# A change to a kernel

A Trainium2 kernel in raw Bass. Each change is traced through the code before it is run; then its result is given, and at the end why.

## The inputs

From the reference program:

~~~python
kernel_name = 'mk_prb_d1_jaxref_r4_de8ee5'
~~~

The reference program's inputs, by name, type and shape:

~~~text
L0_attn_X: float32 [8, 512, 256]
L0_attn_Wq: float32 [16, 256, 128]
L0_attn_bq: float32 [16, 128]
L0_attn_Wk: float32 [16, 256, 128]
L0_attn_bk: float32 [16, 128]
L0_attn_Wv: float32 [16, 256, 64]
L0_attn_bv: float32 [16, 64]
L0_attn_Wo: float32 [1024, 256]
L0_attn_bo: float32 [256]
L0_attn_gamma: float32 [256]
L0_attn_beta: float32 [256]
L0_attn_lam: float32 []
L0_ffn_switch_w: float32 [256, 8]
L0_ffn_switch_b: float32 [8]
L0_ffn_w1: float32 [8, 256, 1024]
L0_ffn_b1: float32 [8, 1024]
L0_ffn_w2: float32 [8, 1024, 256]
L0_ffn_b2: float32 [8, 256]
~~~

## The kernel

This version passes the check below. Parts that the changes do not touch are left out, as marked.

~~~python
from contextlib import ExitStack
import concourse.bass as bass
from concourse import mybir
F32 = mybir.dt.float32
F32R = mybir.dt.float32r
I32 = mybir.dt.int32
U32 = mybir.dt.uint32
ALU = mybir.AluOpType
ACT = mybir.ActivationFunctionType
AXX = mybir.AxisListType.X
P, LOG_P = 128, 7
B, S, E = 8, 512, 256
H, D = 16, 64
T = B * S
NT = T // P
KT = E // P
EPS = 1e-5
SCALE = float(D) ** -0.5
OUT_SCALE = 1.0 - 0.8
NE, F = 8, 1024
FT = F // P
FFN_TILE = 256
FFN_TILES = (T + NE * (FFN_TILE - 1)) // FFN_TILE
SLOTS = FFN_TILES * FFN_TILE
FS = FFN_TILE // P
MAXT = T // FFN_TILE
PAIRS = H // 2
QT = S // P
# ... lines 29 to 37 left out
MOMENT_STEPS, RECIPROCAL_STEP = 9, 5
def moments_first(nc, step, stats, mom):
    v = nc.vector
    mean, dif, ve, rec = (mom[:, k, :] for k in (0, 2, 3, 4))
    v.tensor_tensor(mean, stats[:, :, 1], stats[:, :, 4], ALU.add)
    v.tensor_tensor(dif, stats[:, :, 1], stats[:, :, 4], ALU.subtract)
    step(v.tensor_tensor(ve, stats[:, :, 2], stats[:, :, 5], ALU.add))
    v.tensor_scalar(mean, mean, 0.5, None, ALU.mult)
    v.tensor_scalar(dif, dif, 0.5, None, ALU.mult)
    step(v.tensor_scalar(ve, ve, 1.0 / E, EPS, ALU.mult, ALU.add))
    step(v.tensor_tensor(dif, dif, dif, ALU.mult))
    step(v.tensor_tensor(ve, ve, dif, ALU.add))
    step(v.reciprocal(rec, ve))
def moments_second(nc, dve, step, mom, s_root, roots):
    v = nc.vector
    rstd, dif, ve, root = (mom[:, k, :] for k in (1, 2, 3, 5))
    dve.wait_ge(s_root, roots)
    step(v.tensor_tensor(dif, root, root, ALU.mult))
    step(v.tensor_tensor(dif, dif, ve, ALU.mult))
    step(v.tensor_scalar(dif, dif, -0.5, 1.5, ALU.mult, ALU.add))
    step(v.tensor_tensor(rstd, root, dif, ALU.mult))
GROUP = 2 * P
GROUPS = T // GROUP
TURNS = ((0, 2), (2, 9), (9, 16))
# ... lines 62 to 68 left out
FIRST_SHIFT = MOMENT_STEPS + 1
def front_stage(nc, ins, wp_d, xn_d, oW_d, oP_d, consts, slot_u, prob, tile_expert, token, ahead, s_ost):
    with ExitStack() as ctx:
        def sb(name, shape, dt=F32):
            return ctx.enter_context(nc.sbuf_tensor(name, shape, dt))
        def ps(name, shape):
            return ctx.enter_context(nc.psum_tensor(name, shape, F32))
        def sem(name):
            return ctx.enter_context(nc.semaphore(name))
# ... lines 78 to 114 left out
        moment_tiles, (ex,) = then([(f"stats{i}", [P, c, 6], F32) for i, c in enumerate(counts)]
                                + [(f"mom{i}", [P, 7, c], F32) for i, c in enumerate(counts)],
                                [("e", [P, EX, 2, S], F32)])
        stats, mom = moment_tiles[0:len(TURNS)], moment_tiles[len(TURNS):]
# ... lines 119 to 121 left out
        (xin,), pTs = then([("xin", [P, NT, E], F32)],
# ... lines 123 to 127 left out
        tiles, tile_end, base = sb("tiles", [P, NE]), sb("tile_end", [P, NE]), sb("base", [P, NE])
# ... lines 129 to 136 left out
        s_const, s_sw, s_bias = sem("n_const"), sem("n_sw"), sem("n_bias")
        s_x = [sem(f"n_x{n}") for n in range(GROUPS)]
        s_xst, s_stat, s_m, s_root, s_xn = sem("n_xst"), sem("n_stat"), sem("n_mom"), sem("n_root"), sem("n_xn")
        s_xnd = sem("n_xnd")
        s_xtr, s_xT, s_swhi, s_swlo = sem("n_xtr"), sem("n_xT"), sem("n_swhi"), sem("n_swlo")
        s_raw, s_rawv = [sem(f"w_raw{a}") for a in range(2)], [sem(f"w_rawv{a}") for a in range(2)]
        s_wvhi, s_wvlo = sem("w_vhi"), sem("w_vlo")
        s_wqs = sem("w_qs")
        s_wqhi, s_wqlo, s_wst = sem("w_qhi"), sem("w_qlo"), [sem(f"w_st{j}") for j in range(2)]
        s_ones, s_slots, s_hot, s_table, s_token, s_hot_dve = (sem(f"r_{x}") for x in ("ones", "slots", "hot", "table", "token", "hot_dve"))
        s_marks = sem("r_marks")
        s_lg, s_rd, s_re, s_rank, s_route = sem("r_lg"), sem("r_dve"), sem("r_exp"), sem("r_rank"), sem("r_route")
        s_w, s_wv = [sem(f"a_w{j}") for j in range(2)], [sem(f"a_wv{a}") for a in range(2)]
        s_dup = [[sem(f"a_dup{j}{u}") for u in range(2)] for j in range(2)]
        s_xhi, s_xlo = sem("a_xhi"), sem("a_xlo")
        s_proj, s_hi, s_lo, s_vp, s_v = sem("a_proj"), sem("a_hi"), sem("a_lo"), sem("a_vp"), sem("a_v")
        s_score, s_max, s_exp = sem("a_score"), sem("a_max"), sem("a_exp")
        s_rec, s_e2, s_comb = sem("a_rec"), sem("a_e2"), sem("a_comb")
        s_tr, s_pT, s_pv, s_ohi, s_o = sem("a_tr"), sem("a_pT"), sem("a_pv"), sem("a_ohi"), sem("a_o")
        s_lam, s_bq = sem("a_lam"), sem("a_bq")
# ... lines 157 to 181 left out
        def one_hot(engine, c, s_done):
            engine.tensor_scalar(low_hot_of(c), marks[:, 0:P], line[:, c:c + 1], None, ALU.is_equal)
            engine.tensor_scalar(high_hot[:, c, :], marks[:, P:P + SC], column[:, c:c + 1],
                                 consts[:, C_TOKEN + c:C_TOKEN + c + 1], ALU.is_equal, ALU.mult).then_inc(s_done, 1)
# ... lines 186 to 205 left out
        def normed(n):
            if n in ACT_GROUPS:
                return s_xn, 2 * ACT_GROUPS.index(n) + 2
            return s_xnd, 2 * DVE_GROUPS.index(n) + 2
# ... lines 210 to 214 left out
        def _(sp):
# ... lines 216 to 284 left out
            for n in range(9, GROUPS):
# ... lines 286 to 333 left out
        def _(pool):
            def split_x(quarter):
# ... lines 336 to 342 left out
                nc.gpsimd.tensor_tensor(xl[:, :, quarter * P:(quarter + 1) * P], x, hi.bitcast(F32), ALU.subtract
                                        ).then_inc(s_xlo, 1)
            def low_v(pair):
                pool.wait_ge(s_wvhi, pair + 1)
                nc.gpsimd.tensor_tensor(wv_of(pair, 1), wv_of(pair, 1, wv_raw), wv_of(pair, 0).bitcast(F32),
                                        ALU.subtract).then_inc(s_wvlo, 1)
            def store_xn(n):
                pool.wait_ge(*normed(n))
                pool.dma_start(xn_v[n], xin[:, 2 * n:2 * n + 2, :]).then_inc(s_xst, 16)
            def low_qk(pair, half):
                pool.wait_ge(s_wqhi, 2 * pair + half + 1)
                j, a, b = pair % 2, half * HALF, (half + 1) * HALF
                nc.gpsimd.tensor_tensor(w[j][:, 1, a:b], raw[j][:, a:b], w[j][:, 0, a:b].bitcast(F32),
                                        ALU.subtract).then_inc(s_wqlo, 1)
            for e in range(NE):
                last_op = nc.gpsimd.memset(weight[:, e:e + 1], float(NE - e))
            last_op.then_inc(s_ones, 1)
            low_qk(0, 0)
            pool.wait_ge(s_xhi, 1)
            nc.gpsimd.tensor_tensor(xl[:, :, 0:S], xT[:, :, 0:S], xh[0][:, :, :].bitcast(F32), ALU.subtract
# ... lines 363 to 366 left out
            nc.gpsimd.tensor_tensor(wv[0][:, 1, :, 2 * P:WVC], sw[:, :, :], wv[0][:, 0, :, 2 * P:WVC].bitcast(F32),
                                    ALU.subtract).then_inc(s_swlo, 1)
# ... lines 369 to 373 left out
            for n in range(7, GROUPS):
                store_xn(n)
            for g in range(STEPS):
# ... lines 377 to 382 left out
                nc.gpsimd.tensor_scalar(e2, e2, rrec[:, g % 4, 1:2], lam[:, 0:1], ALU.mult, ALU.mult).then_inc(s_e2, 1)
# ... lines 384 to 407 left out
            for s in range(FS):
                ahead.gather(pool, 1, s)
        @block.scalar
        def _(act):
# ... lines 412 to 426 left out
            def root(i):
                act.wait_ge(s_m, FIRST_SHIFT * i + RECIPROCAL_STEP)
                nc.scalar.activation(mom[i][:, 5, :], mom[i][:, 4, :], ACT.Sqrt).then_inc(s_root, 1)
            def normalise(n):
                i = turn_of(n)
                act.wait_ge(s_m, FIRST_SHIFT * (i + 1))
                for s in range(2):
                    c = 2 * (n - TURNS[i][0]) + s
                    tile = xin[:, 2 * n + s, :]
                    nc.scalar.activation(tile, tile, ACT.Identity, bias=mom[i][:, 6, c:c + 1],
                                         scale=mom[i][:, 1, c:c + 1]).then_inc(s_xn, 1)
# ... lines 438 to 451 left out
            def copy_pT(g):
                pair, st = g // TPP, g % TPP
                act.wait_ge(s_tr, g + 1)
                if g == 0:
                    act.wait_ge(s_xst, 16 * GROUPS)
# ... lines 457 to 468 left out
            root(0)
# ... lines 470 to 481 left out
            root(1)
# ... lines 483 to 494 left out
            root(2)
# ... lines 496 to 505 left out
            for n in range(11, GROUPS):
                evacuate(n)
            for g in range(STEPS):
# ... lines 509 to 516 left out
                for m in range(2):
# ... lines 518 to 524 left out
                    nc.scalar.activation(ex[:, g % EX, m, :], p_score[g % 2][:, m, :], ACT.Exp,
                                         bias=nmax[:, g % 2, m:m + 1],
                                         accum_out=rsum[:, g % 4, m:m + 1]).then_inc(s_exp, 1)
# ... lines 528 to 563 left out
        def _(dve):
            vec = nc.vector
            done = {i: 0 for i in range(len(TURNS))}
            def step_of(i):
                def step(ins_):
                    done[i] += 1
                    ins_.then_inc(s_m, 1)
                    dve.wait_ge(s_m, FIRST_SHIFT * i + done[i])
                return step
            def statistics(i):
                a, b = TURNS[i]
                for n in range(a, b):
                    dve.wait_ge(s_x[n], 16)
                    for s in range(2):
                        vec.bn_stats(stats[i][:, 2 * (n - a) + s, :], xin[:, 2 * n + s, :]).then_inc(s_stat, 1)
                dve.wait_ge(s_stat, 2 * b)
                moments_first(nc, step_of(i), stats[i], mom[i])
            def shift_and_scale(i):
                step = step_of(i)
                moments_second(nc, dve, step, mom[i], s_root, i + 1)
                step(vec.scalar_tensor_tensor(out=mom[i][:, 6, :], in0=mom[i][:, 0, :], scalar=-1.0,
                                              in1=mom[i][:, 1, :], op0=ALU.mult, op1=ALU.mult))
            def normalise(n):
                i = turn_of(n)
                for s in range(2):
                    c = 2 * (n - TURNS[i][0]) + s
                    tile = xin[:, 2 * n + s, :]
                    vec.tensor_scalar(tile, tile, mom[i][:, 0, c:c + 1], mom[i][:, 1, c:c + 1],
                                      ALU.subtract, ALU.mult).then_inc(s_xnd, 1)
            def routing():
                done = [0]
                def step(ins_):
                    done[0] += 1
                    ins_.then_inc(s_rd, 1)
                def ready():
                    dve.wait_ge(s_rd, done[0])
                dve.wait_ge(s_lg, NT)
                step(vec.tensor_reduce(col[:, :], lg[:, :, :], AXX, ALU.max))
                yield
                ready()
                step(vec.tensor_tensor(lg[:, :, :], lg[:, :, :], col[:, :].unsqueeze(2).to_broadcast(tne),
                                       ALU.subtract))
# ... lines 606 to 610 left out
                step(vec.tensor_reduce(den[:, :], exr[:, :, :], AXX, ALU.add))
                yield
                ready()
                step(vec.reciprocal(prob[:, :], den[:, :]))
                yield
                dve.wait_ge(s_ones, 2)
                step(vec.tensor_tensor(exr[:, :, :], oh[:, :, :], weight[:, :].unsqueeze(1).to_broadcast(tne),
                                       ALU.mult))
                yield
                ready()
                step(vec.tensor_reduce(col[:, :], exr[:, :, :], AXX, ALU.max))
                yield
                ready()
                step(vec.tensor_tensor(oh[:, :, :], exr[:, :, :], col[:, :].unsqueeze(2).to_broadcast(tne),
                                       ALU.is_equal))
                yield
                assert done[0] == ONEHOT
                dve.wait_ge(s_rank, 1)
                cnt = pC.rearrange("p t e -> p e t")
                for e in range(NE):
                    last_op = vec.tensor_tensor_scan(inc[:, e, :], ones[:, 0:NT], cnt[:, e, :], 0.0,
                                                     ALU.mult, ALU.add)
                step(last_op)
                yield
                ready()
                step(vec.tensor_tensor(exc[:, :, :], inc[:, :, :], cnt, ALU.subtract))
                yield
                ready()
                step(vec.tensor_tensor(lg[:, :, :], pR, exc[:, :, :].rearrange("p e t -> p t e"), ALU.add))
                yield
                em = [P, NE, MAXT]
                step(vec.tensor_tensor(more, inc[:, :, NT - 1:NT].to_broadcast(em),
                                       consts[:, C_J:C_J + MAXT].unsqueeze(1).to_broadcast(em), ALU.is_gt))
                yield
                ready()
                step(vec.tensor_reduce(tiles[:, :], more, AXX, ALU.add))
                yield
                ready()
                step(vec.tensor_tensor_scan(tile_end[:, :], ones[:, 0:NE], tiles[:, :], 0.0, ALU.mult, ALU.add))
                yield
                ready()
                step(vec.tensor_tensor(base[:, :], tile_end[:, :], tiles[:, :], ALU.subtract))
                yield
                ready()
                step(vec.tensor_scalar(base[:, :], base[:, :], float(FFN_TILE), None, ALU.mult))
                yield
                ready()
                step(vec.tensor_tensor(lg[:, :, :], lg[:, :, :], base[:, :].unsqueeze(1).to_broadcast(tne), ALU.add))
                yield
                ready()
                step(vec.tensor_tensor(lg[:, :, :], lg[:, :, :], oh[:, :, :], ALU.mult))
                yield
                ready()
                step(vec.tensor_reduce(col[:, :], lg[:, :, :], AXX, ALU.add))
# ... lines 665 to 675 left out
                vec.scalar_tensor_tensor(out=line[:, :], in0=column[:, :], scalar=-float(P), in1=col[:, :],
                                         op0=ALU.mult, op1=ALU.add).then_inc(s_slots, 1)
                yield
                fe = [P, FFN_TILES, NE]
                step(vec.tensor_tensor(past, tile_end[:, :].unsqueeze(1).to_broadcast(fe),
                                       consts[:, C_T:C_T + FFN_TILES].unsqueeze(2).to_broadcast(fe), ALU.is_le))
                yield
                ready()
                step(vec.tensor_reduce(te_f[:, :], past, AXX, ALU.add))
# ... lines 685 to 691 left out
            def low_part(pair, what):
# ... lines 693 to 696 left out
                vec.scalar_tensor_tensor(out=parts[what[0]][u][:, 1, :], in0=bank_of(pair, what)[:, :], scalar=b,
                                         in1=parts[what[0]][u][:, 0, :].bitcast(F32),
                                         op0=ALU.add, op1=ALU.subtract).then_inc(s_lo, 1)
            def add_bv(n):
# ... lines 701 to 704 left out
                rows = bv[:, 2 * P * (it % QT):2 * P * (it % QT + 1)]
                banks = v_banks(n)
                if not with_logits(n):
                    vec.tensor_tensor(v[it % 2][:, 2 * half:2 * half + 2, :],
                                      banks[0][0].rearrange("p (t d) -> p t d", d=2 * P),
                                      rows.unsqueeze(1).to_broadcast([P, 2, 2 * P]), ALU.add).then_inc(s_v, 1)
                    return
                for s, (bank, o) in enumerate(banks):
                    t = n // PAIRS * QT + 2 * half + s
                    vec.tensor_tensor(lg[:, t, :], bank[:, 2 * P:WVC], swb[:, :], ALU.add).then_inc(s_lg, 1)
                    last_op = vec.tensor_tensor(v[it % 2][:, 2 * half + s, :], bank[:, 0:2 * P], rows, ALU.add)
                last_op.then_inc(s_v, 1)
            def reciprocals(g):
                dve.wait_ge(s_exp, 2 * g + 2)
                vec.reciprocal(rrec[:, g % 4, :], rsum[:, g % 4, :]).then_inc(s_rec, 1)
            def combine(g):
# ... lines 721 to 724 left out
                vec.scalar_tensor_tensor(out=pm[:, g % 4, :], in0=ex[:, g % EX, 0, :], scalar=rrec[:, g % 4, 0:1],
                                         in1=ex[:, g % EX, 1, :], op0=ALU.mult, op1=ALU.add).then_inc(s_comb, 1)
            def low_o(pair):
                dve.wait_ge(s_ohi, parted(pair))
                vec.tensor_tensor(oT[:, 1, :], p_pv[:, :], oT[:, 0, :].bitcast(F32), ALU.subtract
                                  ).then_inc(s_o, 1)
# ... lines 731 to 737 left out
            vec.tensor_scalar(bias[:, :, 0:2], bias[:, :, 0:2], SCALE, None, ALU.mult).then_inc(s_bq, 1)
            vec.tensor_scalar(lam[:, :], lam[:, :], -1.0, None, ALU.mult).then_inc(s_lam, 1)
# ... lines 740 to 745 left out
            for n in range(9, GROUPS):
# ... lines 747 to 750 left out
            for g in range(STEPS):
# ... lines 752 to 755 left out
                vec.tensor_reduce(nmax[:, g % 2, :], p_score[g % 2][:, :, :], AXX, ALU.max,
# ... lines 757 to 766 left out
                if st == 2 and pair >= 2 and not whole(pair - 2):
                    low_o(pair - 2)
# ... lines 769 to 780 left out
            assert next(route_on, "over") == "over"
# ... lines 782 to 785 left out
            def w1_low(n):
                for k in range(KT):
                    dve.wait_ge(ahead.s_w1hi, KT * n + k + 1)
                    w1p = ahead.tiles["w1p"][n]
                    vec.tensor_tensor(w1p[:, 1, k, :], ahead.tiles["w1"][n][:, k, :], w1p[:, 0, k, :].bitcast(F32),
                                      ALU.subtract).then_inc(ahead.s_w1lo, 1)
            w1_low(0)
            low_o(NPAIRS - 2)
            dve.wait_ge(ahead.s_xhi, 1)
            vec.tensor_tensor(ahead.xsp[0][:, 1, :, :], ahead.p_x[0][:, :, :], ahead.xsp[0][:, 0, :, :].bitcast(F32),
                              ALU.subtract).then_inc(ahead.s_xlo, 1)
            w1_low(1)
        @block.tensor
        def _(pe):
            def transpose_x(n):
                pe.wait_ge(*normed(n))
                if n >= 4:
                    pe.wait_ge(s_xT, n - 3)
                for k in range(KT):
                    for s in range(2):
                        last_op = nc.tensor.transpose(pX[n % 4][:, k, s * P:(s + 1) * P],
                                                      xin[:, 2 * n + s, k * P:(k + 1) * P], ident)
                last_op.then_inc(s_xtr, 1)
# ... lines 809 to 814 left out
            def project(pair, what):
# ... lines 816 to 839 left out
                for k in range(KT):
                    for c, (a, b) in enumerate(((0, 0), (0, 1), (1, 0))):
                        last_op = nc.tensor.matmul(bank[:, :], weights(j, a, what[0], u, k), x_part(batch, b, k, 0, S),
                                                   start=(k == 0 and c == 0), stop=(k == KT - 1 and c == 2))
                last_op.then_inc(s_proj, 1)
            def values(n):
# ... lines 846 to 858 left out
                for s, (bank, o) in enumerate(v_banks(n)):
                    c = (2 * half + s) * P
                    for k in range(KT):
                        for i, (a, b) in enumerate(((0, 0), (0, 1), (1, 0))):
                            last_op = nc.tensor.matmul(bank[:, o:o + columns], x_part(batch, a, k, c, c + P),
                                                       wv[it % 2][:, b, k, 0:columns],
                                                       start=(k == 0 and i == 0), stop=(k == KT - 1 and i == 2))
                last_op.then_inc(s_vp, 1)
            def scores(g):
# ... lines 868 to 873 left out
                for m in range(2):
                    for part in range(2):
                        last_op = nc.tensor.matmul(p_score[g % 2][:, m, :],
                                                   qs[j][u][:, m, qt * P:(qt + 1) * P], ks[j][u][:, m, part, :],
                                                   start=(part == 0), stop=(part == 1))
                last_op.then_inc(s_score, 1)
            def transposes(g):
# ... lines 881 to 885 left out
                for k in range(QT):
                    last_op = nc.tensor.transpose(p_tr[:, k, :], pm[:, g % 4, k * P:(k + 1) * P], ident)
                last_op.then_inc(s_tr, 1)
            def times_v(pair, key_tiles):
# ... lines 890 to 897 left out
                for k in key_tiles:
                    for u in range(2):
                        c = j * P + u * D
                        last_op = nc.tensor.matmul(p_pv[u * D:(u + 1) * D, :], v[it % 2][:, k, c:c + D],
                                                   pT[j][u][:, k, :], start=(k == 0), stop=(k == QT - 1))
                if key_tiles[-1] == QT - 1:
                    last_op.then_inc(ahead.s_last_pv if pair == NPAIRS - 1 else s_pv, 1)
            def find_tokens(quarter):
# ... lines 906 to 910 left out
                for c in range(NT // 4 * quarter, NT // 4 * (quarter + 1)):
                    last_op = nc.tensor.matmul(p_token, low_hot_of(c), high_hot[:, c, :],
                                               start=(c == 0), stop=(c == NT - 1))
                if quarter == 3:
                    last_op.then_inc(s_table, 1)
            def first_transposes():
                pe.wait_ge(s_token, 1)
                pe.wait_ge(ahead.landed["xs"][0], 16 * FS)
                for k in range(KT):
                    for s in range(FS):
                        last_op = nc.tensor.transpose(ahead.p_x[0][:, k, s * P:(s + 1) * P],
                                                      ahead.tiles["xs"][0][s][:, k * P:(k + 1) * P], ident)
                last_op.then_inc(ahead.s_tr, 1)
# ... lines 924 to 934 left out
            for n in range(11, GROUPS):
                transpose_x(n)
            pe.wait_ge(s_xT, GROUPS)
# ... lines 938 to 964 left out
class Ahead:
    def __init__(self, nc, ins, xn_d, tile_expert, token, oT, warm, sem):
        sems = {k: [sem(f"f_{k}{j}") for j in range(2)] for k in ("xs", "w1", "w2", "b1", "b2")}
        self.oT, self.warm = oT, warm
        self.s_tr, self.s_xhi, self.s_xlo = sem("f_tr"), sem("f_xhi"), sem("f_xlo")
        self.s_w1hi, self.s_w1lo = sem("f_w1hi"), sem("f_w1lo")
        self.s_last_pv, self.s_last_hi, self.s_last_lo = sem("a_last_pv"), sem("a_last_hi"), sem("a_last_lo")
        self.nc, self.ins, self.xn_d, self.tile_expert, self.token, self.landed = nc, ins, xn_d, tile_expert, token, sems
        self.rest = [P, FS * 2 * E + 2 * FT + 2 * E]
        self.p_last = None
        with ExitStack() as early:
            def two(name, shape, dt=F32):
                return [early.enter_context(nc.sbuf_tensor(f"{name}_{j}", shape, dt)) for j in range(2)]
            self.tiles = {"w1p": two("w1p", [P, 2, KT, F], F32R), "w1": two("w1", [P, KT, F]),
                          "w2": two("w2", [P, FT, E])}
            self.tiles["xs"] = [two(f"xs{j}", [P, E]) for j in range(FS)]
            self.tiles["b1"], self.tiles["b2"] = two("b1", [P, FT]), two("b2", [P, E])
            two("w2p_place", [P, 2, FT, E])
            self.xsp = two("xsp", [P, 2, KT, FFN_TILE], F32R)
        with ExitStack() as early:
            for bank in range(6):
                early.enter_context(nc.psum_tensor(f"bank{bank}", [P, S], F32))
            self.p_x = [early.enter_context(nc.psum_tensor(f"p_x{j}", [P, KT, FFN_TILE], F32)) for j in range(2)]
# ... lines 988 to 995 left out
    def gather(self, pool, n, s):
        c = n * FS + s
        pool.indirect_dma_start(
            out=self.tiles["xs"][n % 2][s][:, :], out_offset=None, in_=self.xn_d,
            in_offset=bass.IndirectOffsetOnAxis(ap=self.token[:, c:c + 1], axis=0)
        ).then_inc(self.landed["xs"][n % 2], 16)
def ffn_and_output_stage(nc, ins, ys_d, oW_d, oP_d, consts, tile_expert, slot_u, prob, ahead, s_oT, out):
    with ExitStack() as ctx:
        def sb(name, shape, dt=F32):
            return ctx.enter_context(nc.sbuf_tensor(name, shape, dt))
        def ps(name, shape):
            return ctx.enter_context(nc.psum_tensor(name, shape, F32))
        def sem(name):
# ... lines 1009 to 1014 stand in the diff
            with ExitStack() as early:
                was = [early.enter_context(nc.sbuf_tensor(*x)) for x in first]
            return was, [ctx.enter_context(nc.sbuf_tensor(*x)) for x in second]
        w1p, w1, w2, b1, b2, xs = (ahead.tiles[k] for k in ("w1p", "w1", "w2", "b1", "b2", "xs"))
        sb("w1p_home", [P, 2, KT, F])
        op0 = sb("op0", o_shape, F32R)
        of = [sb(f"of{c}", [P, WHOLE, G]) for c in range(2)]
        sb("of_home", [P, 2 * (KT * F - WHOLE * G)])
        op1 = sb("op1", o_shape, F32R)
        sb("loads_home", ahead.rest)
        w2p = [sb(f"w2p_{j}", [P, 2, FT, E], F32R) for j in range(2)]
        xsp, p_x = ahead.xsp, ahead.p_x
        sb("xsp_home", [P, 2, 2, KT, FFN_TILE])
        (h,), acc = then([("h", [P, HG, 2, FFN_TILE], F32)], [(f"acc{r}", [P, 2, E], F32) for r in range(R)])
        hp0 = sb("hp0", [P, 2, FT, FFN_TILE], F32R)
        (hp1,), (op2,) = then([("hp1", [P, 2, FT, FFN_TILE], F32R)], [("op2", o_shape, F32R)])
        hp, op = [hp0, hp1], [op0, op1, op2]
        y = [sb(f"y{j}", [P, FS, E]) for j in range(2)]
        wo, wop = sb("wo", [P, PAIRS, E]), sb("wop", [P, 2, PAIRS, E], F32R)
        BO_LOW = 32
        rows, bo_rows, bop = sb("rows", [P, 3, E]), sb("bo_rows", [P, E]), sb("bop", [P, E], F32R)
        ones, ones_r = sb("out_ones", [P, P]), sb("ones_r", [P, P], F32R)
# ... lines 1037 to 1044 stand in the diff
        p_o = p_x + [ps(f"p_o{a}", [P, 2, E]) for a in range(2)]
        ps("p_x_home", [P, 2 * S])
        def sems(name):
            return [sem(f"{name}{j}") for j in range(2)]
        s_xs, s_w1, s_w2, s_b1, s_b2 = (ahead.landed[k] for k in ("xs", "w1", "w2", "b1", "b2"))
# ... lines 1050 to 1059 stand in the diff
        s_hhi, s_hlo = sem("f_hhi"), sem("f_hlo")
        s_w2hi, s_w2lo, s_w2lo_dve = sem("f_w2hi"), sem("f_w2lo"), sem("f_w2lo_dve")
        ident = consts[:, C_ID:C_ID + P]
        ys_v = ys_d.rearrange("(n s p) e -> n p s e", s=FS, p=P)
        THREE = ((0, 0), (0, 1), (1, 0))
        X_AT, HALF_F = 1, FT // 2
        LOOPED = FFN_TILES - 1
        assert LOOPED % 2 == 0 and LOOPED >= 6
        def op_free(engine, n):
            if n == 0:
                engine.wait_ge(s_h, HG * (FFN_TILES - 1))
            elif n == 1:
# ... lines 1072 to 1075 left out
            else:
                engine.wait_ge(s_oy, n - OPS + 1)
# ... lines 1078 to 1090 left out
        def turns(body, before_last=None, after_third=None):
            def run(engine):
# ... lines 1093 to 1096 left out
                with engine.Fori(1, LOOPED // 2 - 1) as i:
# ... lines 1098 to 1106 left out
        def _(sp):
# ... lines 1108 to 1129 left out
            def store(n, j):
                sp.wait_ge(s_yb, n + 1)
                sp.dma_start(ys_v[bass.ds(n, 1)].rearrange("a p s e -> (a p) s e"), y[j][:, :, :]
                             ).then_inc(s_st[j], 16)
# ... lines 1134 to 1137 left out
            def load_x(n):
                if n >= R:
                    sp.wait_ge(s_out, 2 * (n - R) + 2)
                sp.dma_start(x[n % R][:, :, :], x_v[n]).then_inc(s_x[n % R], 16)
# ... lines 1142 to 1146 left out
            def load_parts(n):
                op_free(sp, n)
                for c in range(2):
                    sp.dma_start(op[n % OPS][:, c, WHOLE:PAIRS, :].bitcast(F32), oP_v[:, c, :, n * G:(n + 1) * G]
                                 ).then_inc(s_op[n % OPS], 16)
            def first_of_output():
                sp.dma_start(wo[:, :, :], ins["wo"]).then_inc(s_wo, 16)
                sp.dma_start(rows[:, :, :], ins["out_rows"]).then_inc(s_rows_in, 16)
                sp.wait_ge(s_oT, 16 * B * PAIRS)
                for n in range(R):
# ... lines 1157 to 1167 left out
            def store_out(n):
                sp.wait_ge(s_out, 2 * n + 2)
                sp.dma_start(out_v[n], acc[n % R][:, :, :]).then_inc(s_ost[n % R], 16)
            for n in range(GROUPS):
                if n + OPS < GROUPS:
                    load_whole(n + OPS)
                    load_parts(n + OPS)
                if n >= 2:
                    store_out(n - 2)
                    if n - 2 + R < GROUPS:
                        load_x(n - 2 + R)
            store_out(GROUPS - 2)
            store_out(GROUPS - 1)
            for r in range(R):
                sp.wait_ge(s_ost[r], 16 * (GROUPS // R))
            sp.wait_ge(s_st[0], 16 * (LOOPED // 2 + 1))
            sp.wait_ge(s_st[1], 16 * (LOOPED // 2))
        @block.gpsimd
        def _(pool):
            nc.gpsimd.memset(ones[:, :], 1.0).then_inc(s_ones, 1)
            nc.gpsimd.memset(bo_rows[:, :], 0.0).then_inc(s_ones, 1)
            def gather(n):
                pool.wait_ge(s_tr, n - 1)
                for s in range(FS):
                    ahead.gather(pool, n, s)
            for n in range(FFN_TILES):
# ... lines 1194 to 1199 left out
                nc.gpsimd.tensor_tensor(w2p[j][:, 1, 0:f, :], w2[j][:, 0:f, :], w2p[j][:, 0, 0:f, :].bitcast(F32),
                                        ALU.subtract).then_inc(s_w2lo, 1)
            def add_beta(n):
                pool.wait_ge(s_x[n % R], 16 * (n // R + 1))
                nc.gpsimd.tensor_tensor(x[n % R][:, :, :], x[n % R][:, :, :],
                                        beta.unsqueeze(1).to_broadcast([P, 2, E]), ALU.add).then_inc(s_xb, 1)
            def fetch(n):
                r = n % R
                if n >= R:
                    pool.wait_ge(s_base, 2 * (n - R) + 2)
# ... lines 1210 to 1216 left out
            for n in range(R):
                add_beta(n)
            pool.wait_ge(s_st[0], 16 * (LOOPED // 2 + 1))
            pool.wait_ge(s_st[1], 16 * (LOOPED // 2))
            for n in range(GROUPS):
                fetch(n)
                if n >= R:
                    add_beta(n)
        @block.scalar
        def _(act):
# ... lines 1227 to 1231 left out
            def body(t):
# ... lines 1233 to 1243 left out
                                             bias=b1[j][:, f:f + 1]).then_inc(s_gelu, 1)
                    act.wait_ge(s_gelu, n * FT + 2 * g + 2)
                    nc.scalar.copy(hp[j][:, 0, 2 * g:2 * g + 2, :], h[:, g, :, :]).then_inc(s_hhi, 1)
                    if g == X_AT and t.first():
                        x_high(1, 1, True)
                if t.has(1) and not t.first():
                    x_high(n + 1, 1 - j, not t.after(1))
                if not t.first():
                    act.wait_ge(s_w2[j], 16 * (t.half + 1))
                    nc.scalar.copy(w2p[j][:, 0, :, :], w2[j][:, :, :]).then_inc(s_w2hi, 1)
                if t.exact and n == 1:
                    act.wait_ge(ahead.s_last_pv, 1)
# ... lines 1256 to 1264 stand in the diff
                act.wait_ge(s_bo, 2)
                nc.scalar.copy(bop[:, :], bo_rows[:, :]).then_inc(s_wohi, 1)
            def high_o(n):
                act.wait_ge(s_of[n % 2], 16 * (n // 2 + 1))
                op_free(act, n)
                nc.scalar.copy(op[n % OPS][:, 0, 0:WHOLE, :], of[n % 2][:, :, :]).then_inc(s_ohi, 1)
            turns(body, after_third=output_weights)(act)
# ... lines 1272 to 1283 stand in the diff
            def x_low(n, j):
                dve.wait_ge(s_xhi, n + 1)
                v.tensor_tensor(xsp[j][:, 1, :, :], p_x[j][:, :, :], xsp[j][:, 0, :, :].bitcast(F32),
                                ALU.subtract).then_inc(s_xlo, 1)
            def w1_high(n, j, half, k, fresh):
                if k == 0:
                    dve.wait_ge(s_w1[j], 16 * (half + 1))
                    if not fresh:
                        dve.wait_ge(s_h, HG * (n - 1))
                v.tensor_copy(w1p[j][:, 0, k, :], w1[j][:, k, :]).then_inc(s_w1hi, 1)
            def w1_low(n, j, k):
                dve.wait_ge(s_w1hi, KT * n + k + 1)
                v.tensor_tensor(w1p[j][:, 1, k, :], w1[j][:, k, :], w1p[j][:, 0, k, :].bitcast(F32),
                                ALU.subtract).then_inc(s_w1lo, 1)
            def add_b2(n, j, half, fresh):
                dve.wait_ge(s_y, n + 1)
                dve.wait_ge(s_b2[j], 16 * (half + 1))
                if not fresh:
                    dve.wait_ge(s_st[j], 16 * half)
                v.tensor_tensor(y[j][:, :, :], p_y[j][:, :, :], b2[j][:, :].unsqueeze(1).to_broadcast([P, FS, E]),
                                ALU.add).then_inc(s_yb, 1)
            def body(t):
                n, j = t.n, t.j
                if t.first():
# ... lines 1308 to 1310 left out
                    v.tensor_tensor(w2p[0][:, 1, :, :], w2[0][:, :, :], w2p[0][:, 0, :, :].bitcast(F32), ALU.subtract
# ... lines 1312 to 1317 left out
                for g in range(HG):
# ... lines 1319 to 1321 left out
                    v.tensor_tensor(hp[j][:, 1, 2 * g:2 * g + 2, :], h[:, g, :, :],
                                    hp[j][:, 0, 2 * g:2 * g + 2, :].bitcast(F32), ALU.subtract).then_inc(s_hlo, 1)
# ... lines 1324 to 1328 left out
                        else:
                            w1_low(n + 1, 1 - j, g - KT)
                if t.has(1) and not t.first():
                    x_low(n + 1, 1 - j)
                if t.exact and n == 1:
                    dve.wait_ge(ahead.s_last_hi, 1)
                    v.tensor_tensor(ahead.oT[:, 1, :], ahead.p_last[:, :], ahead.oT[:, 0, :].bitcast(F32), ALU.subtract
                                    ).then_inc(ahead.s_last_lo, 1)
                if t.after(1):
                    add_b2(n - 1, 1 - j, t.half_before, not t.after(3))
            assert HG == 2 * KT
# ... lines 1340 to 1346 stand in the diff
                                bop[BO_LOW:BO_LOW + 1, :].bitcast(F32), ALU.subtract).then_inc(s_bo, 1)
                v.tensor_tensor(wop[:, 1, :, :], wo[:, :, :], wop[:, 0, :, :].bitcast(F32), ALU.subtract
                                ).then_inc(s_wolo, 1)
            def low_o(n):
                dve.wait_ge(s_ohi, n + 1)
                v.tensor_tensor(op[n % OPS][:, 1, 0:WHOLE, :], of[n % 2][:, :, :],
                                op[n % OPS][:, 0, 0:WHOLE, :].bitcast(F32), ALU.subtract).then_inc(s_olo, 1)
            turns(body, after_third=output_weights)(dve)
            dve.wait_ge(s_w2hi, FFN_TILES)
            v.tensor_tensor(w2p[0][:, 1, HALF_F:FT, :], w2[0][:, HALF_F:FT, :], w2p[0][:, 0, HALF_F:FT, :].bitcast(F32),
                            ALU.subtract).then_inc(s_w2lo_dve, 1)
            for n in range(OPS):
                low_o(n)
            add_b2(FFN_TILES - 1, 0, LOOPED // 2, False)
            def base(n):
                r = n % R
                dve.wait_ge(s_ff[r], 32 * (n // R + 1))
                dve.wait_ge(s_xb, n + 1)
                for s in range(2):
# ... lines 1366 to 1414 stand in the diff
                pe.wait_ge(s_xs[j], 16 * FS * (half + 1))
                if not fresh:
                    pe.wait_ge(s_xlo, n - 1)
                for k in range(KT):
                    for s in range(FS):
                        last_op = nc.tensor.transpose(p_x[j][:, k, s * P:(s + 1) * P],
                                                      xs[j][s][:, k * P:(k + 1) * P], ident)
                last_op.then_inc(s_tr, 1)
            def hidden(t):
                n, j = t.n, t.j
                pe.wait_ge(s_xlo, n + 1)
                pe.wait_ge(s_w1lo, KT * (n + 1))
                for g in range(HG):
                    if t.after(1) or g >= 2:
                        pe.wait_ge(s_gelu, (n * HG + g - 1) * 2)
                    for f in range(2 * g, 2 * g + 2):
                        for k in range(KT):
                            for c, (a, b) in enumerate(THREE):
                                last_op = nc.tensor.matmul(
                                    p_h[g % 2][:, f % 2, :], w1p[j][:, a, k, f * P:(f + 1) * P], xsp[j][:, b, k, :],
                                    start=(k == 0 and c == 0), stop=(k == KT - 1 and c == 2))
                    last_op.then_inc(s_h, 1)
                    if g == X_AT and t.first():
                        transposes(1, 1, 0, True)
            def outputs(n, j, fresh):
# ... lines 1440 to 1443 left out
                for s in range(FS):
                    for f in range(FT):
                        for c, (a, b) in enumerate(THREE):
                            last_op = nc.tensor.matmul(
                                p_y[j][:, s, :], hp[j][:, a, f, s * P:(s + 1) * P], w2p[j][:, b, f, :],
                                start=(f == 0 and c == 0), stop=(f == FT - 1 and c == 2))
                last_op.then_inc(s_y, 1)
            def body(t):
                hidden(t)
                if t.has(1) and not t.first():
                    transposes(t.n + 1, 1 - t.j, t.half_next, not t.after(1))
                if t.after(1):
                    outputs(t.n - 1, 1 - t.j, not t.after(3))
            turns(body)(pe)
            pe.wait_ge(s_w2lo_dve, 1)
            outputs(FFN_TILES - 1, 0, False)
            pe.wait_ge(s_wohi, 4)
            pe.wait_ge(s_wolo, 1)
            for n in range(GROUPS):
                c, r = n % OPS, n % R
# ... lines 1464 to 1470 stand in the diff
                        for i, (e, f) in enumerate(THREE):
                            last_op = nc.tensor.matmul(
                                p_o[r][:, s, :], op[c][:, e, k, s * P:(s + 1) * P], wop[:, f, k, :],
                                start=False, stop=(k == PAIRS - 1 and i == 2))
                last_op.then_inc(s_oy, 1)
def build(nc, ins, out):
    wp_d = nc.dram_tensor("weight_parts_scratch", [PAIRS, P, 2, WPAIR], F32).ap()
    xn_d = nc.dram_tensor("xn_scratch", [T, E], F32).ap()
    ys_d = nc.dram_tensor("ys_scratch", [SLOTS, E], F32).ap()
    oW_d = nc.dram_tensor("oT_whole_scratch", [WHOLE, P, T], F32).ap()
    oP_d = nc.dram_tensor("oT_parts_scratch", [PAIRS - WHOLE, P, 2, T], F32).ap()
    with ExitStack() as ctx:
        def sb(name, shape, dt=F32):
            return ctx.enter_context(nc.sbuf_tensor(name, shape, dt))
# ... lines 1485 to 1490 left out
        ahead = Ahead(nc, ins, xn_d, tile_expert, token, oT, warm, lambda name: ctx.enter_context(nc.semaphore(name)))
        front_stage(nc, ins, wp_d, xn_d, oW_d, oP_d, consts, slot_u, prob, tile_expert, token, ahead, s_oT)
        ffn_and_output_stage(nc, ins, ys_d, oW_d, oP_d, consts, tile_expert, slot_u, prob, ahead, s_oT, out)
def kernel(L0_attn_X, L0_attn_Wq, L0_attn_bq, L0_attn_Wk, L0_attn_bk, L0_attn_Wv, L0_attn_bv, L0_attn_Wo,
# ... lines 1495 to 1514 left out
    arrays = {
        "x": a(L0_attn_X).reshape(T, E),
# ... lines 1517 to 1527 left out
        "w2": a(L0_ffn_w2).reshape(NE, FT, P, E).transpose(0, 2, 1, 3),
        "b1": a(L0_ffn_b1).reshape(NE, FT, P).transpose(0, 2, 1),
        "b2": np.broadcast_to(a(L0_ffn_b2)[:, None, :], (NE, P, E)),
        "wo": a(L0_attn_Wo).reshape(PAIRS, P, E).transpose(1, 0, 2),
# ... lines 1532 to 1536 left out
    out = nc.dram_tensor("out", [T, E], F32, kind="ExternalOutput").ap()
    build(nc, ins, out)
    r = run_bass_kernel_spmd(nc, [{"in_" + k: x for k, x in arrays.items()}], core_ids=[0])
    return r.results[0]["out"].reshape(B, S, E)
~~~

## The check

Each version is built for the chip and then run in the instruction-level simulator with its race detector on. The run must end, and the outputs must be finite and agree with the reference within bounds. A version can fail by a data race, a semaphore race, a deadlock, NaN or inf, wrong values, a read of memory that it has not written, or a refusal by the build. The simulator fills memory that was never written with NaN and refuses most reads of bytes that still belong to an earlier tile.

## Change 1, to the kernel above

~~~diff
--- before.py
+++ after.py
@@ -1009,6 +1009,8 @@
             return ctx.enter_context(nc.semaphore(name))
         HG = FT // 2
         G, R, GROUPS = 2 * P, 4, T // (2 * P)
+        OUT_TURNS = [(n, n + 1) for n in range(0, GROUPS - 2, 2)] + [(GROUPS - 2,), (GROUPS - 1,)]
+        STEPS_OF_TURN = 6
         OPS = 3
         o_shape = [P, 2, PAIRS, G]
         def then(first, second):
@@ -1037,8 +1039,9 @@
         gamma, beta = rows[:, 1, :], rows[:, 2, :]
         x = [sb(f"x{r}", [P, 2, E]) for r in range(R)]
         ff = [[sb(f"ff{r}{s}", [P, E]) for s in range(2)] for r in range(R)]
-        ostats = [sb(f"ostats{a}", [P, 4, 6]) for a in range(2)]
+        squares = [y[1][:, s, :] for s in range(FS)]
         mom = [sb(f"omom{a}", [P, 6, 4]) for a in range(2)]
+        wo_mean, bo_mean = sb("wo_mean", [P, PAIRS]), sb("bo_mean", [P, 1])
         warm = ahead.warm
         p_h = [ps(f"p_h{a}", [P, 2, FFN_TILE]) for a in range(2)]
         p_y = [ps(f"p_y{j}", [P, FS, E]) for j in range(2)]
@@ -1050,10 +1053,11 @@
         s_st = sems("f_st")
         s_wo, s_rows_in, s_ones, s_scaled = sem("o_wo"), sem("o_rows"), sem("o_ones"), sem("o_scaled")
         s_wohi, s_wolo, s_bo = sem("o_wohi"), sem("o_wolo"), sem("o_bo")
+        s_mean, s_centred = sem("o_mean"), sem("o_centred")
         s_op, s_of = [sem(f"o_op{c}") for c in range(OPS)], [sem(f"o_of{c}") for c in range(2)]
         s_ohi, s_olo = sem("o_hi"), sem("o_lo")
         s_x, s_ff, s_ost = ([sem(f"o_{w}{r}") for r in range(R)] for w in ("x", "ff", "st"))
-        s_oy, s_bn, s_d, s_root = sem("o_y"), sem("o_bn"), sem("o_d"), sem("o_root")
+        s_oy, s_sq, s_d, s_root = sem("o_y"), sem("o_sq"), sem("o_d"), sem("o_root")
         s_xb, s_base, s_t, s_out = sem("o_xb"), sem("o_base"), sem("o_t"), sem("o_out")
         s_h, s_gelu, s_y, s_yb = sem("f_h"), sem("f_gelu"), sem("f_y"), sem("f_yb")
         s_tr, s_xhi, s_xlo, s_w1hi, s_w1lo = ahead.s_tr, ahead.s_xhi, ahead.s_xlo, ahead.s_w1hi, ahead.s_w1lo
@@ -1256,9 +1260,8 @@
                     act.wait_ge(s_oT, 16 * (B * PAIRS - 1))
                     nc.scalar.copy(ahead.oT[:, 0, :], ahead.p_last[:, :]).then_inc(ahead.s_last_hi, 1)
             def output_weights():
-                act.wait_ge(s_wo, 16)
+                act.wait_ge(s_centred, 2)
                 nc.scalar.copy(wop[:, 0, :, :], wo[:, :, :]).then_inc(s_wohi, 1)
-                act.wait_ge(s_rows_in, 16)
                 nc.scalar.copy(bop[:, :], rows[:, 0, :]).then_inc(s_wohi, 1)
                 act.wait_ge(s_ones, 1)
                 nc.scalar.copy(ones_r[:, :], ones[:, :]).then_inc(s_wohi, 1)
@@ -1272,12 +1275,25 @@
             for n in range(OPS):
                 high_o(n)
             nc.scalar.activation(warm[:, :], consts[:, 0:4], ACT.Sqrt)
-            for q in range(GROUPS // 2):
-                for n in (2 * q + OPS, 2 * q + OPS + 1):
-                    if n < GROUPS:
-                        high_o(n)
-                act.wait_ge(s_d, MOMENT_STEPS * q + RECIPROCAL_STEP)
-                nc.scalar.activation(mom[q % 2][:, 5, :], mom[q % 2][:, 4, :], ACT.Sqrt).then_inc(s_root, 1)
+            def square(n, i, k):
+                act.wait_ge(s_oy, n + 1)
+                if n == 0:
+                    act.wait_ge(s_st[1], 16 * (LOOPED // 2))
+                for s in range(2):
+                    if n >= 1:
+                        act.wait_ge(s_sq, 2 * n + s - 1)
+                    nc.scalar.activation(squares[s], p_o[n % R][:, s, :], ACT.Square,
+                                         accum_out=mom[i % 2][:, 0, 2 * k + s:2 * k + s + 1]).then_inc(s_sq, 1)
+            def root(i, c):
+                act.wait_ge(s_d, STEPS_OF_TURN * i + 2)
+                nc.scalar.activation(mom[i % 2][:, 3, 0:c], mom[i % 2][:, 2, 0:c], ACT.Sqrt).then_inc(s_root, 1)
+            for i, groups in enumerate(OUT_TURNS):
+                for k, n in enumerate(groups):
+                    square(n, i, k)
+                    if n == groups[-1]:
+                        root(i, 2 * len(groups))
+                    if n + OPS < GROUPS:
+                        high_o(n + OPS)
         @block.vector
         def _(dve):
             v = nc.vector
@@ -1340,7 +1356,19 @@
             def output_weights():
                 dve.wait_ge(s_rows_in, 16)
                 v.tensor_scalar(rows[:, 1:3, :], rows[:, 1:3, :], OUT_SCALE, None, ALU.mult).then_inc(s_scaled, 1)
+                dve.wait_ge(s_wo, 16)
+                v.tensor_reduce(wo_mean[:, :], wo[:, :, :], AXX, ALU.add).then_inc(s_mean, 1)
+                v.tensor_reduce(bo_mean[:, :], rows[:, 0, :], AXX, ALU.add).then_inc(s_mean, 1)
+                dve.wait_ge(s_mean, 2)
+                v.tensor_scalar(wo_mean[:, :], wo_mean[:, :], 1.0 / E, None, ALU.mult).then_inc(s_mean, 1)
+                v.tensor_scalar(bo_mean[:, :], bo_mean[:, :], 1.0 / E, None, ALU.mult).then_inc(s_mean, 1)
+                dve.wait_ge(s_mean, 4)
+                v.tensor_tensor(wo[:, :, :], wo[:, :, :], wo_mean[:, :].unsqueeze(2).to_broadcast([P, PAIRS, E]),
+                                ALU.subtract).then_inc(s_centred, 1)
+                v.tensor_scalar(rows[:, 0, :], rows[:, 0, :], bo_mean[:, 0:1], None, ALU.subtract
+                                ).then_inc(s_centred, 1)
                 dve.wait_ge(s_wohi, 2)
+                dve.wait_ge(s_centred, 2)
                 dve.wait_ge(s_ones, 2)
                 v.tensor_copy(bo_rows[0:1, :], bop[0:1, :].bitcast(F32)).then_inc(s_bo, 1)
                 v.tensor_tensor(bo_rows[BO_LOW:BO_LOW + 1, :], rows[BO_LOW:BO_LOW + 1, 0, :],
@@ -1366,49 +1394,51 @@
                     v.scalar_tensor_tensor(out=x[r][:, s, :], in0=ff[r][s][:, :],
                                            scalar=prob[:, 2 * n + s:2 * n + s + 1], in1=x[r][:, s, :],
                                            op0=ALU.mult, op1=ALU.add).then_inc(s_base, 1)
-            def normed(n):
-                r, m = n % R, mom[n // 2 % 2]
+            def times_gamma(n):
+                r = n % R
+                dve.wait_ge(s_oy, n + 1)
                 if n >= R:
                     dve.wait_ge(s_ost[r], 16 * (n // R))
-                for s in range(2):
-                    k = 2 * (n % 2) + s
-                    v.scalar_tensor_tensor(out=acc[r][:, s, :], in0=p_o[r][:, s, :], scalar=m[:, 0, k:k + 1],
-                                           in1=gamma, op0=ALU.subtract, op1=ALU.mult).then_inc(s_t, 1)
-            def result(n):
-                r, m = n % R, mom[n // 2 % 2]
-                dve.wait_ge(s_t, 2 * n + 2)
+                v.tensor_tensor(acc[r][:, :, :], p_o[r][:, :, :], gamma.unsqueeze(1).to_broadcast([P, 2, E]), ALU.mult
+                                ).then_inc(s_t, 1)
+            def result(n, m, k):
+                r = n % R
+                dve.wait_ge(s_t, n + 1)
                 dve.wait_ge(s_base, 2 * n + 2)
                 for s in range(2):
-                    k = 2 * (n % 2) + s
-                    v.scalar_tensor_tensor(out=acc[r][:, s, :], in0=acc[r][:, s, :], scalar=m[:, 1, k:k + 1],
+                    v.scalar_tensor_tensor(out=acc[r][:, s, :], in0=acc[r][:, s, :],
+                                           scalar=m[:, 5, 2 * k + s:2 * k + s + 1],
                                            in1=x[r][:, s, :], op0=ALU.mult, op1=ALU.add).then_inc(s_out, 1)
-            for q in range(GROUPS // 2):
-                a = q % 2
+            for i, groups in enumerate(OUT_TURNS):
+                m = mom[i % 2]
+                total, ve, rec, near, dif, rstd = (m[:, row, 0:2 * len(groups)] for row in range(6))
                 done = [0]
                 def step(ins_):
                     done[0] += 1
                     ins_.then_inc(s_d, 1)
-                    dve.wait_ge(s_d, MOMENT_STEPS * q + done[0])
-                    if done[0] == RECIPROCAL_STEP:
-                        if 2 * q + OPS < GROUPS:
-                            low_o(2 * q + OPS)
-                        base(2 * q)
-                        base(2 * q + 1)
-                for c in range(2):
-                    n = 2 * q + c
-                    dve.wait_ge(s_oy, n + 1)
-                    for s in range(2):
-                        last_op = v.bn_stats(ostats[a][:, 2 * c + s, :], p_o[n % R][:, s, :])
-                    last_op.then_inc(s_bn, 1)
-                dve.wait_ge(s_bn, 2 * q + 2)
-                moments_first(nc, step, ostats[a], mom[a])
-                moments_second(nc, dve, step, mom[a], s_root, q + 1)
-                for c in range(2):
-                    normed(2 * q + c)
-                if 2 * q + OPS + 1 < GROUPS:
-                    low_o(2 * q + OPS + 1)
-                for c in range(2):
-                    result(2 * q + c)
+                    dve.wait_ge(s_d, STEPS_OF_TURN * i + done[0])
+                for n in groups:
+                    times_gamma(n)
+                    if n != groups[-1] and n + OPS < GROUPS:
+                        if n >= 2:
+                            base(n)
+                        low_o(n + OPS)
+                dve.wait_ge(s_sq, 2 * groups[-1] + 2)
+                step(v.tensor_scalar(ve, total, 1.0 / E, EPS, ALU.mult, ALU.add))
+                step(v.reciprocal(rec, ve))
+                for n in groups:
+                    if not (n >= 2 and n != groups[-1] and n + OPS < GROUPS):
+                        base(n)
+                if groups[-1] + OPS < GROUPS:
+                    low_o(groups[-1] + OPS)
+                dve.wait_ge(s_root, i + 1)
+                step(v.tensor_tensor(dif, near, near, ALU.mult))
+                step(v.tensor_tensor(dif, dif, ve, ALU.mult))
+                step(v.tensor_scalar(dif, dif, -0.5, 1.5, ALU.mult, ALU.add))
+                step(v.tensor_tensor(rstd, near, dif, ALU.mult))
+                assert done[0] == STEPS_OF_TURN
+                for k, n in enumerate(groups):
+                    result(n, m, k)
         @block.tensor
         def _(pe):
             def transposes(n, j, half, fresh):
@@ -1464,7 +1494,8 @@
                 pe.wait_ge(s_op[c], 32 * (n // OPS + 1))
                 pe.wait_ge(s_olo, n + 1)
                 if n >= R:
-                    pe.wait_ge(s_t, 2 * (n - R) + 2)
+                    pe.wait_ge(s_t, n - R + 1)
+                    pe.wait_ge(s_sq, 2 * (n - R) + 2)
                 for s in range(2):
                     nc.tensor.matmul(p_o[r][:, s, :], ones_r[:, :], bop[:, :], start=True, stop=False)
                     for k in range(PAIRS):
~~~

### Trace

1. The hunks, in order.
- `OUT_TURNS` = (0,1),(2,3),…,(12,13),(14,),(15,): nine turns; `STEPS_OF_TURN` = 6.
- `ostats` goes; `squares` aliases `y[1][:, s, :]`; `wo_mean` [P,8] and `bo_mean` [P,1] are new.
- New semaphores `s_mean`, `s_centred`; `s_bn` becomes `s_sq`.
- ACT `output_weights` waits `s_centred >= 2` in place of `s_wo` and `s_rows_in`.
- The ACT output loop gains `square` (reads `p_o[n % R]`, writes `squares`, accumulates into `mom` row 0) and a new `root`; `high_o` moves.
- DVE `output_weights` centres `wo` and `rows[:, 0, :]` in place.
- DVE `normed` becomes `times_gamma` (one `s_t` increment per group); `bn_stats` and the moment helpers go; a six-step turn comes in.
- PE waits `s_t >= n-R+1` and `s_sq >= 2(n-R)+2`.

2. Weight centring. DVE waits `s_rows_in` and `s_wo` before the reductions, so the two waits removed from ACT are carried by `s_centred >= 2`. `s_mean` counts 1, 2 (sums), wait 2, then 3, 4 (scaling), wait 4, then the subtractions; each same-engine read has its wait. The earlier scaling touches `rows[:, 1:3, :]`, disjoint from row 0. Is there a cycle? DVE increments `s_centred` before it waits `s_wohi >= 2`, and ACT's two copies need only `s_centred`; none forms. `dve.wait_ge(s_centred, 2)` covers the later DVE reads of `rows` and `wo`.

3. Values. Subtracting from each row of `wo` and from `bo` its mean over E makes each output row of `p_o` zero-mean, so `total / E + EPS` is variance plus EPS. `total, ve, rec, near, dif, rstd` are rows 0 to 5; `root` writes row 3 from row 2, `result` reads row 5. The result is `(p_o * gamma) * rstd + x`, equal to the old form. Turns 7 and 8 use columns 0:2 for writes and reads alike, so no unwritten column of `mom` is read. The arithmetic holds up.

4. Semaphore counts. `s_d`: six steps per turn; `root(i)` waits `6i+2`, the reciprocal: 2 at i=0, 26 at i=4, 50 at i=8. `s_sq`: 2 per group; DVE waits 4 at turn 0, 20 at turn 4, 32 at turn 8, where the total is 32. `s_t`: `result(n)` waits n+1, matching one increment per `times_gamma` in rising n. `s_base`: turn 0 issues base(0), base(1) after the reciprocal; turn 1 issues base(2) early and base(3) late; turn 6 base(12), base(13); then 14, 15. The order is rising, so `2n+2` is right. `low_o` and `high_o` run for 3, 4, …, 15 in order. All counts agree.

5. Deadlock? ACT turn 0: square(0), high_o(3), square(1), root(0), high_o(4). high_o(3) needs `s_oy >= 1` and its load. DVE turn 0: times_gamma(0), low_o(3), times_gamma(1), wait `s_sq >= 4`, two steps, base(0), base(1), low_o(4) needing `s_ohi >= 5`, which ACT gives after root(0), which needs only `s_d >= 2`. PE group 4 needs `s_olo >= 5`, `s_t >= 1`, `s_sq >= 2`, all from turn 0. Turn 1: base(2) needs `s_xb >= 3` and fetch(2), neither dependent on this turn. Turn 2: times_gamma(4) waits `s_ost[0] >= 16`; SP issues store_out(0) at n=2, after loads for group 5 that need `s_oy >= 3`. base(4) needs load_x(4), issued right after. No cycle shows in the printed lines; `load_whole` is left out.

6. The `squares` alias. `y[1]` is written by `add_b2` and read by `store`. square(0) waits `s_st[1] >= 16 * (LOOPED // 2)`; with FFN_TILES = (4096 + 8·255)//256 = 23 and LOOPED = 22 that is 176, the eleven stores of odd tiles. The last `add_b2` writes `y[0]`. The rewrite of `squares[s]` at group n waits `s_sq >= 2n+s-1`, the increment of group n-1, slot s (n=1: 1 and 2). That access is ordered.

7. Reuse of `mom` row 0. square in turn i+2 overwrites row 0, read by the first step of turn i; ACT passed root(i+1), waiting `s_d >= 6(i+1)+2`, so the read is complete. root(i+2) overwrites row 3 after `s_d >= 6(i+2)+2`, beyond the steps of turn i that read it. Row 5 is rewritten by DVE in turn i+2, many waited steps after `result` of turn i, on the same queue. ACT's part is closed by the `s_d` waits.

8. PSUM banks. `p_o[r]` is [P, 2, 256] fp32: 2·256·4 = 2048 bytes, exactly one bank, on all 128 partitions. PE against readers: the overwrite at group n waits both `s_t` and `s_sq` for group n-4, and both readers wait `s_oy >= n+1`. PE is kept apart from each.

9. The two readers against each other. Before the change only DVE read `p_o` in this phase. Now:
- ACT: `act.wait_ge(s_oy, n + 1)` then `nc.scalar.activation(squares[s], p_o[n % R][:, s, :], ACT.Square, ...)`.
- DVE: `dve.wait_ge(s_oy, n + 1)` then `v.tensor_tensor(acc[r][:, :, :], p_o[r][:, :, :], gamma..., ALU.mult)`.

Does anything order them? `square(n)` waits `s_oy`, `s_st[1]` and its own `s_sq`; it never waits `s_t`. `times_gamma(n)` waits `s_oy` and `s_ost`; DVE's `s_sq` wait comes after all `times_gamma` of the turn.
n=0: ACT's last waits are `s_of`, `op_free`, `s_oy >= 1`, `s_st[1]`; DVE's prior work is low_o(0..2) and `add_b2`, whose waits on ACT (`s_ohi` up to 3) precede square(0). Both are released by the same increment of `s_oy` and read bank `p_x[0]`.
n=1: DVE passed low_o(3), hence `s_ohi >= 4`, which follows square(0) but not square(1); ACT has no wait on DVE until root(0). Unordered again, on `p_x[1]`.
n=9: times_gamma(9) follows low_o(11), which follows square(8) only.
n=15: ACT passed root(7), which follows times_gamma(14) only; DVE passed `s_root >= 8`, before square(15).
The Trainium skill, "PSUM — Partial Sum Buffer", states that any two different engines on one bank and quadrant at once raise a collision, a ScalarE read against a VectorE read included, whether or not the columns overlap, and that colliding readers mostly get wrong data. Here both engines cover all four quadrants of one bank with no semaphore between them, in every group: an unordered PSUM bank conflict, first at group 0.

10. Operands. `Square` with an fp32 PSUM input, SBUF output and an SBUF `accum_out` has the form of a legal ACTIVATE; whether the accumulator starts from zero per instruction the Trainium skill does not say, and the semantics are those of the `Exp` line's `accum_out`. `times_gamma` has one PSUM tensor input. The `bo_rows` subtraction has both inputs at partition 32. SBUF loses 192 bytes and gains about 36 per partition.

11. Weighing. The build should accept the kernel, counts balance, no cycle shows, and values are right in principle. The one fault found is structural and holds on every schedule: ACT's `square(n)` and DVE's `times_gamma(n)` read the same `p_o` bank with only the shared `s_oy` wait before them. The run is expected to stop at group 0 of the output phase with a PSUM bank conflict; a pass would need the detector to let read against read on one bank through.

Verdict before the run: it fails with a data race (chance of passing: 27 in 100).

### Result

The version failed with a data race.

~~~text
PsumBankConflict: PSUM bank conflict (core 0): Activation READ(p_x0) and the earlier DVE READ(p_x0) both use PSUM bank 6, partitions 0-31, and nothing orders them: the earlier instruction is DVE instruction #2324 and engine Activation is only synchronized with DVE instructions through #2320.
Prior Instruction I-24026 : DVE TensorTensor wait:S[o_y]>=1 out=[dt.float32@acc0_set:[[512, 128], [1, 512]]] in=[dt.float32@p_x0_set:[[512, 128], [1, 512]], dt.float32@rows_set+256:[[768, 128], [0, 2], [1, 256]]] op=AluOpType.mult  update:S[o_t]++1
Current Instruction I-23660 : ACT Activation wait:S[f_st1]>=176 out=[dt.float32@y1_set:[[512, 128], [1, 256]], dt.float32@omom0_set:[[24, 128], [1, 1]]] in=[dt.float32@p_x0_set:[[512, 128], [1, 256]], 0, 1, 0] func=ActivationFunctionType.Square  update:S[o_sq]++1
~~~

## Trying a fix

Step 9 found it: the DVE `times_gamma(0)` multiply, waiting `S[o_y]>=1`, and the Activation `square(0)` both read `p_x0`, bank 6, with no order after DVE #2320. `times_gamma(n)` must wait for group n's squares, `s_sq >= 2 * n + 2`; DVE already depends on every `high_o` that precedes them.

~~~diff
--- before.py
+++ after.py
@@ -1398,4 +1398,5 @@
                 r = n % R
                 dve.wait_ge(s_oy, n + 1)
+                dve.wait_ge(s_sq, 2 * n + 2)
                 if n >= R:
                     dve.wait_ge(s_ost[r], 16 * (n // R))
~~~

Two squares per group put DVE's read after both ACT reads, in all sixteen groups, and PE still waits for both readers. The new risk is a cycle: `square(n)` follows only earlier roots and `high_o` copies that DVE has already served or waited for, and group 0 needs stores of `y[1]` issued from earlier work. That looks free of cycles. What remains is a fault in the output phase that the early stop hid, likely small. Chance of passing: 84 in 100.

The patched version passed the check.

The pass confirms that the message's fault is gone and that the build and race detector accept the order; the patched version was not run on a chip. It cures the fault and keeps the change, giving up DVE work beside group n's squares, such as `base(n)` where it is issued early. The forecast's "`square(n)` follows only earlier roots and `high_o` copies" is too narrow: it also waits `s_oy`, which `times_gamma(n)` waits too. The turn's later `s_sq` wait is now redundant. That no cycle forms rested partly on left-out lines, such as those of `load_whole` and `op_free`; the run to the end bears it out.

## Why change 1 failed

The rule stands in the Trainium skill, "PSUM — Partial Sum Buffer": two different engines on one bank and quadrant at once collide, read against read included. In the passing kernel `bn_stats` and `normed` both ran on DVE, so this phase had a single reading engine. By that page a chip would be harmed whenever the reads overlap: status 1004 and mostly wrong read data (not run).

The trace in hindsight. Steps 8 and 9 decided it and hold: a whole bank per tile, and two readers with only `s_oy` in common. The first result settles step 11's doubt: the checker refuses read against read by two different engines on one bank and quadrant when nothing orders them. Step 5 rested on left-out lines (`load_whole`, parts of `fetch` and `op_free`), and step 10 took the `accum_out` behaviour from the `Exp` line; the failing run stopped at group 0 and settled neither. The patched version ran to the end with values within bounds, which bears both out in the simulator. No second fault showed.

To carry over. When a change brings a second engine to a PSUM bank, as reader or writer, in a 32-partition quadrant that another engine uses, check that completion semaphores order the two accesses, directly or through a third engine. Between two readers, a shared wait on the matmul's semaphore orders both after PE but leaves them unordered against each other.
